# A change to a kernel

A Trainium2 kernel in Tile. Each change is traced through the code before it is run; then its result is given, and at the end why.

## The inputs

From the reference program:

~~~python
kernel_name = 'mk_adaln_d1_jaxref_r4_ee8f5a'
_drawn_inputs = setup_inputs
def setup_inputs(seed: int=0):
    np.random.seed(seed)
    _w = jnp.asarray
    def _L0_attn_setup():
        import jax, jax.numpy as jnp
        import numpy as np
        DIM = 256
        HEADS = 16
        HEAD_DIM = DIM // HEADS
        SCALE = float(HEAD_DIM ** (-0.25))
        ROPE_BASE = 10000.0
        def apply_rope(x):
            B, N, H, D = x.shape
            half = D // 2
            inv_freq = 1.0 / ROPE_BASE ** (jnp.arange(half, dtype=jnp.float32) / half)
            freqs = jnp.arange(N, dtype=jnp.float32)[:, None] * inv_freq[None, :]
            cos = jnp.cos(freqs)[None, :, None, :].astype(x.dtype)
            sin = jnp.sin(freqs)[None, :, None, :].astype(x.dtype)
            x1, x2 = (x[..., :half], x[..., half:])
            return jnp.concatenate([x1 * cos - x2 * sin, x1 * sin + x2 * cos], axis=-1)
        key = jax.random.key(seed)
        k1, k2, k3 = jax.random.split(key, 3)
        x = jax.random.normal(k1, (4, 1024, DIM), dtype=jnp.float32)
        w_qkv = jax.random.normal(k2, (DIM, 3 * DIM), dtype=jnp.float32) * 0.02
        w_out = jax.random.normal(k3, (DIM, DIM), dtype=jnp.float32) * 0.02
        return {'x': x, 'w_qkv': w_qkv, 'w_out': w_out}
    _L0_attn_in = _L0_attn_setup()
    def _L0_ffn_setup():
        import jax, jax.numpy as jnp
        import numpy as np
        B, S, D, H, E = (2, 512, 256, 1024, 8)
        key = jax.random.key(seed)
        k0, k1, k2, k3 = jax.random.split(key, 4)
        x = jax.random.normal(k0, (B, S, D), dtype=jnp.float32)
        router_w = jax.random.normal(k1, (E, D), dtype=jnp.float32) * 0.02
        w1 = jax.random.normal(k2, (E, D, H), dtype=jnp.float32) * 0.02
        w2 = jax.random.normal(k3, (E, H, D), dtype=jnp.float32) * 0.02
        return {'x': x, 'router_w': router_w, 'w1': w1, 'w2': w2}
    _L0_ffn_in = _L0_ffn_setup()
    _L0_c = _w((lambda *s: np.random.randn(*s).astype(np.float32) * 0.05)(8, 256))
    _L0_wmod = _w((lambda *s: np.random.randn(*s).astype(np.float32) * 0.05)(256, 6 * 256) * 256 ** (-0.5))
    _d = {'L0_attn_x': _L0_attn_in['x'], 'L0_attn_w_qkv': _L0_attn_in['w_qkv'], 'L0_attn_w_out': _L0_attn_in['w_out'], 'L0_ffn_router_w': _L0_ffn_in['router_w'], 'L0_ffn_w1': _L0_ffn_in['w1'], 'L0_ffn_w2': _L0_ffn_in['w2'], 'L0_c': _L0_c, 'L0_wmod': _L0_wmod}
    _x0 = _d['L0_attn_x']
    _d['L0_attn_x'] = jax.random.normal(jax.random.fold_in(jax.random.key(seed), 1), (8, 512, 256), dtype=_x0.dtype)
    del _x0
    return _d
def setup_inputs(seed=0):
    import zlib
    import numpy as np
    out = dict(_drawn_inputs(seed))
    spreads = {}
    factors = {'L0_attn_w_qkv': 8.0,
     'L0_attn_w_out': 8.0,
     'L0_ffn_router_w': 3.299,
     'L0_ffn_w1': 2.946,
     'L0_ffn_w2': 2.867,
     'L0_c': 2.839,
     'L0_wmod': 2.832}
    for name, (base, spread) in spreads.items():
        noise = np.random.default_rng([zlib.crc32(name.encode()), seed]).standard_normal(out[name].shape)
        drawn = base * np.exp(spread * noise) if base else spread * noise
        out[name] = jnp.asarray(drawn.astype(out[name].dtype))
    for name, factor in factors.items():
        out[name] = (out[name] * factor).astype(out[name].dtype)
    return out
~~~

## The kernel

This version passes the check below. Parts that the changes do not touch are left out, as marked.

~~~python
from contextlib import ExitStack
from heapq import heappop, heappush
import concourse.bass as bass
import concourse.tile as tile
from concourse import mybir
from concourse.bass import IndirectOffsetOnAxis, ds, ts
from concourse.masks import make_identity, make_upper_triangular
from concourse._compat import with_exitstack
F32 = mybir.dt.float32
I32 = mybir.dt.int32
AF = mybir.ActivationFunctionType
ALU = mybir.AluOpType
AX = mybir.AxisListType
PSUM = bass.MemoryType.PSUM
DRAM = bass.MemoryType.DRAM
P = 128
HEADS = 16
HD = 16
HALF = HD // 2
Q = 32
PAIR = 2 * HD
GH = P // HD
LN_EPS = 1e-5
FLOOR = 0.25
LARGE = 2.0**96
XS = 4
LEVEL = {
    "open": 0, "early": 0, "middle": 0, "late": 0, "rows": 0, "route": 0, "scatter": 0, "plan": 0
}
TAKE = [(1, 1), (5, 1), (3, 1), (2, 2), (2, 2), (2, 2), (4, 2), (0, 1)]
class Later:
    def __init__(self, tile_, shape, steps, part=None):
        self.tile, self.shape, self.steps, self.part = tile_, list(shape), steps, part
    def _then(self, shape, name, *args, **kw):
        return Later(self.tile, shape, self.steps + [(name, args, kw)], self.part)
    def of(self, part):
        return Later(self.tile, self.shape, self.steps, part)
    def __getitem__(self, index):
# ... lines 39 to 50 left out
    def rearrange(self, pattern, **sizes):
        def terms(side):
            out, group = [], None
            for w in side.replace("(", " ( ").replace(")", " ) ").split():
                if w == "(":
                    group = []
                elif w == ")":
                    out.append(group)
                    group = None
                elif group is not None:
                    group.append(w)
                else:
                    out.append([w])
            return out
        left, right = (terms(s) for s in pattern.split("->"))
        known = dict(sizes)
        for group, n in zip(left, self.shape):
            free = [w for w in group if w not in known]
            for w in group:
                n = n // known[w] if w in known else n
            if free:
                known[free[0]] = n
        shape = []
        for group in right:
            n = 1
            for w in group:
                n *= known[w]
            shape.append(n)
        return self._then(shape, "rearrange", pattern, **sizes)
    def unsqueeze(self, at):
        return self._then(self.shape[:at] + [1] + self.shape[at:], "unsqueeze", at)
    def to_broadcast(self, shape):
        return self._then(shape, "to_broadcast", shape)
    def bitcast(self, dtype):
        return self._then(self.shape, "bitcast", dtype)
    @property
    def free(self):
        n = 1
        for s in self.shape[1:]:
            n *= s
        return n
    def now(self):
        ap = self.tile.now()
        for name, args, kw in self.steps:
            ap = getattr(ap, name)(*args, **kw)
        return ap
def now(a):
    if isinstance(a, Later):
        return a.now()
    if isinstance(a, Place):
        return a.now()
    return a
class Place(Later):
    def __init__(self, pool, shape, dtype, tag, bufs, name):
        Later.__init__(self, self, shape, [])
        self.pool, self.dtype, self.tag, self.bufs, self.name = pool, dtype, tag, bufs, name
        self.ap, self.users, self.left, self.held = None, [], 0, False
        self.writes, self.reads = {}, {}
    def now(self):
        if self.ap is None:
            self.ap = self.pool.tile(
                self.shape, self.dtype, tag=self.tag, name=self.name, bufs=self.bufs
            )
        return self.ap
class Work:
    def __init__(self, at, engine, us, level, give):
        self.at, self.engine, self.us, self.level, self.give = at, engine, us, level, give
        self.behind, self.ahead, self.tiles = set(), [], []
        self.table, self.landing, self.bytes, self.indirect = None, 0.0, 0, False
        self.end = None
    def __lt__(self, other):
        return (self.level, self.at) < (other.level, other.at)
class Plan:
    SIGNAL = 0.2
    NEXT = {"DVE": 0.08, "ACT": 0.1}
    DRAIN = {"PE": 0.16}
    TABLE = 1.3
    RATE = 0.26
    def __init__(self, tc, before=None):
        self.tc, self.works, self.level, self.open = tc, [], 0, None
        self.before = set(before.works) if before else set()
    def tile(self, pool, shape, tag, name, bufs=1, dtype=F32):
        return Place(pool, shape, dtype, tag, bufs, name)
    def do(self, engine, us, give, r=(), w=(), after=(), landing=0.0, mb=0.0, table=None, hold=()):
        work = Work(len(self.works), engine, us, self.level, give)
        work.landing, work.bytes, work.table = landing, mb, table
        self.works.append(work)
        self._uses(work, r, w)
        for h in hold:
            self._use(work, h)
        work.behind |= {a for a in after if a is not None}
        return work
    def _use(self, work, tile_):
        if tile_ not in work.tiles:
            work.tiles.append(tile_)
            tile_.users.append(work)
# ... lines 147 to 167 left out
    def group(self, engine, us, hold=(), w=()):
        return Group(self, engine, us, hold, w)
    def call(self, engine, us, method, out, *args, table=None, **kw):
        reads = [a for a in list(args) + list(kw.values()) if isinstance(a, Later)]
        def give():
            return method(now(out), *[now(a) for a in args], **{k: now(a) for k, a in kw.items()})
        if self.open is not None:
            self.open.add(give, reads, [out])
            return None
        return self.do(engine, us, give, reads, [out], table=table)
    def run(self):
        for w in self.works:
            w.behind -= self.before
            w.waits = len(w.behind)
            for b in w.behind:
                b.ahead.append(w)
# ... lines 184 to 191 left out
        events, table, channel, order, clock = [], None, 0.0, [], 0.0
# ... lines 193 to 261 left out
        self.order = order
        return order
class Group:
    def __init__(self, plan, engine, us, hold, writes):
        self.plan, self.engine, self.us, self.hold = plan, engine, us, hold
        self.gives, self.reads, self.writes = [], [], list(writes)
    def add(self, give, reads, writes):
        self.gives.append(give)
        self.reads += reads
        self.writes += writes
    def __enter__(self):
        self.plan.open = self
        return self
    def __exit__(self, *_):
        self.plan.open = None
        self.work = self.plan.do(
            self.engine, self.us, lambda: [g() for g in self.gives],
            self.reads, self.writes, hold=self.hold,
        )
# ... lines 281 to 295 left out
):
    nc = tc.nc
    B, S, D = x.shape
    E, _, H = w1.shape
    NC = S // P
    KD = D // P
    NH = H // P
    TOK = B * S
    CAP = TOK + P
    ROW = 2 * D + 1 + E
    TID, CW, GATE = D, D + 1, D + 1 + E
# ... lines 307 to 312 left out
    NONE = E * CAP
    SINGLES = E
    PAIRS = (most - taken - SINGLES + 1) // 2
    NB = PAIRS + SINGLES
    FIRST = 2
    LAST = 5
    MORE = SINGLES // 2
    assert PAIRS >= FIRST + E + LAST
    NBMAX = NB
    cpool = ctx.enter_context(tc.tile_pool(name="const", bufs=1))
    wpool = ctx.enter_context(tc.tile_pool(name="experts", bufs=3))
    p1 = ctx.enter_context(tc.tile_pool(name="p1", bufs=1))
    p2 = ctx.enter_context(tc.tile_pool(name="p2", bufs=2))
    pb = ctx.enter_context(tc.tile_pool(name="pb", bufs=3))
    ps = ctx.enter_context(tc.tile_pool(name="ps", bufs=1, space=PSUM))
    dram = ctx.enter_context(tc.tile_pool(name="dram", bufs=1, space=DRAM))
    slots = dram.tile([NONE + 2 * P, ROW], F32, tag="slots", name="slots")
    acc = dram.tile([TOK + 2 * P, D], F32, tag="acc", name="acc")
    modd = dram.tile([B, 4 * D], F32, tag="modd", name="modd")
    SYNC = mybir.DependencyInfo(mybir.DependencyClass.Sync, mybir.DependencyReason.DATA)
    scattered = []
    gathered = []
    added = []
    copied = []
    def apart(inst, others, why):
        for o in others:
            tc.declare_no_dep(inst.ins, o.ins, reason=why)
    def behind(inst, others, why):
        for o in others:
            tc.add_manual_dep(inst.ins, o.ins.name, SYNC, reason=why)
    L = Plan(tc)
    between = cpool.tile([1, 1], F32, tag="between", name="between")
    def bank(name, tag, bufs):
        return L.tile(ps, [P, 512], tag, name, bufs)
    def late_bank(name):
        return bank(name, "late", 4)
    def early_bank(name):
        return bank(name, "early", 3)
    V, A, T, G = nc.vector, nc.scalar, nc.tensor, nc.gpsimd
    def dve(method, out_, *args, us=None, **kw):
        if us is None:
            us = 0.15 + 0.00104 * out_.free
        return L.call("DVE", us, method, out_, *args, **kw)
    def act(out_, in_, func, us=None, **kw):
        if us is None:
            us = 0.22 + 0.00075 * out_.free + (0.1 if "scale" in kw or "bias" in kw else 0.0)
        table = func if func in (AF.Exp, AF.Gelu) else None
        return L.call("ACT", us, A.activation, out_, in_, func, table=table, **kw)
    def pool(method, out_, *args, us=None, **kw):
        if us is None:
            us = 0.12 + 0.0024 * out_.free
        return L.call("POOL", us, method, out_, *args, **kw)
    def copy(out_, in_):
        return L.call("ACT", 0.22 + 0.00075 * out_.free, A.copy, out_, in_)
    def product(out_, a, b, **kw):
        L.call("PE", 0.0, T.matmul, out_, a, b, **kw)
    def turn(out_, in_):
        L.call("PE", 0.0, T.transpose, out_, in_, ident)
    L.level = -100
    cs = L.tile(cpool, [P, KD, B], "cs", "cs")
    wm = [L.tile(wpool, [P, 6 * D], "w1", f"wmod_{k}", 3) for k in range(KD)]
    wqkv = L.tile(cpool, [P, KD, 3 * D], "wqkv", "wqkv_sb")
    ropec, ropes = (L.tile(cpool, [P, NC, HD], f"rope{i}", f"rope{i}_sb") for i in "cs")
    wout = L.tile(cpool, [P, KD, D], "wout", "wout_sb")
    rw = L.tile(cpool, [P, KD, E], "rw", "rw_sb")
    xs = {}
    def load(view, source, mb, after=()):
        L.do(
            "SP", 0.45, lambda: nc.sync.dma_start(out=view.now(), in_=source), w=[view],
            after=after, landing=1.6, mb=mb,
        )
    def load_x(b, cc=None, after=()):
        if b not in xs:
            xs[b] = L.tile(p2, [P, NC, D], "x", f"x_{b}", XS)
        source = x[b].rearrange("(c p) d -> p c d", p=P)
        if cc is None:
            load(xs[b], source, 0.5, after)
        else:
            load(xs[b][:, cc, :].of(cc), source[:, cc, :], 0.125, after)
# ... lines 392 to 406 left out
    ident = cpool.tile([P, P], F32, tag="ident", name="ident")
    make_identity(nc, ident)
    causal = cpool.tile([P, P], F32, tag="causal", name="causal")
    make_upper_triangular(nc, causal, val=1.0, diag=True)
    earlier = cpool.tile([P, P], F32, tag="earlier", name="earlier")
    make_upper_triangular(nc, earlier, val=1.0, diag=False)
    ones = cpool.tile([P, P], F32, tag="ones", name="ones")
    nc.vector.memset(ones, 1.0)
    own = cpool.tile([P, GH, HD], F32, tag="own", name="own")
# ... lines 416 to 424 left out
    parity = cpool.tile([P, 2], F32, tag="parity", name="parity")
# ... lines 426 to 428 left out
    power = cpool.tile([P, NC], F32, tag="power", name="power")
    nc.vector.memset(power, -0.5)
    vzs = []
    for i in range(3):
        vz = L.tile(cpool, [P, HEADS // 2, 4, HD], f"vz{i}", f"vz{i}")
        nc.gpsimd.memset(vz.now(), 0.0)
        vzs.append(vz)
    least = cpool.tile([P, E, E], F32, tag="least", name="least")
    upto = cpool.tile([P, E, E], F32, tag="upto", name="upto")
# ... lines 438 to 444 left out
    def numbers(shape, pattern, base, step, name):
        t = cpool.tile(shape, F32, tag=name, name=name)
        nc.gpsimd.iota(
            t, pattern=pattern, base=base, channel_multiplier=step,
            allow_small_or_imprecise_dtypes=True,
        )
        return t
    first_slot = numbers([P, E], [[CAP, E]], 0, 0, "first_slot")
    first_slots = numbers([P, E], [[CAP, E]], 0, 1, "first_slots")
    which = numbers([P, 2, E], [[1, 2], [0, E]], 0, 0, "which")
# ... lines 455 to 458 left out
    zeros = cpool.tile([P, ROW], F32, tag="zeros", name="zeros")
    nc.vector.memset(zeros, 0.0)
    count = L.tile(cpool, [P, E], "count", "count")
    done = L.tile(cpool, [P, E], "done", "done")
    nc.vector.memset(count.now(), 0.0)
    nc.vector.memset(done.now(), 0.0)
    SA, CA = 0, 1
    rga, rsb, rcb, rgb = range(4)
    modT = L.tile(cpool, [P, 2, KD, B], "modT", "modT")
    modr = L.tile(cpool, [B, 4, D], "modr", "modr")
    def modulation():
# ... lines 470 to 481 left out
        L.level = 0
# ... lines 483 to 492 left out
        sgn, mag = (L.tile(p1, [B, 2, D], t, t) for t in ("sgn", "mag"))
# ... lines 494 to 499 left out
        modded = L.tile(dram, [1, 1], "modded", "modded")
# ... lines 501 to 506 left out
    def moments(xs_, n, name):
        mv = L.tile(p2, [P, n, 2], f"mv{n}", f"mv_{name}", 3)
        for c, x_ in enumerate(xs_):
            st = L.tile(p2, [P, 6], "st", f"st_{name}_{c}", 4)
            dve(V.bn_stats, st, x_, us=0.42)
            dve(V.bn_aggr, mv[:, c, :], st, us=0.17)
        pool(G.tensor_scalar_add, mv[:, :, 1], mv[:, :, 1], LN_EPS)
        pool(G.tensor_tensor, mv[:, :, 1], mv[:, :, 1], power[:, :n], us=0.4 + 0.18 * n, op=ALU.pow)
        return mv
    class Sequence:
        def __init__(self, b):
            self.b, self.x = b, xs[b]
            self.state = self.kv = self.ksum = None
            self.chunks = {}
        def chunk(self, c):
            return self.x[:, c, :].of(c)
    def open_(b, modded):
        q = Sequence(b)
        q.mv, q.nmr = [], []
        for cs_ in [[c] for c in range(NC)] if b == 0 else [list(range(NC))]:
            n = len(cs_)
            mv = moments([q.chunk(c) for c in cs_], n, f"a_{b}_{cs_[0]}")
            nmr = L.tile(p2, [P, n], f"nmr{n}", f"nmr_{b}_{cs_[0]}", 3)
# ... lines 530 to 533 left out
        q.mod = L.tile(p2, [P, 3, D], "mod", f"mod_{b}", 2)
# ... lines 535 to 542 left out
        q.wo = L.tile(p2, [P, KD, D], "wo", f"wo_{b}", 2)
# ... lines 544 to 547 left out
    def early(q, c):
        b, n = q.b, f"{q.b}_{c}"
        xn = L.tile(p2, [P, D], "xn", f"xn_{n}", 2)
        act(xn, q.chunk(c), AF.Identity, us=0.6, bias=q.nmr[c], scale=q.mv[c])
        tp = early_bank(f"tp_{n}")
        hT = L.tile(p2, [P, KD, P], "hT", f"hT_{n}", 2)
# ... lines 554 to 571 left out
        f = L.tile(p2, [P, 2 * D], "f", f"f_{n}", 4)
        t = L.tile(p2, [P, 2 * D], "t", f"t_{n}", 2)
# ... lines 574 to 594 left out
        dve(V.scalar_tensor_tensor, f, f, 0.0, t, op0=ALU.max, op1=ALU.add)
        q.chunks[c] = {"f": f, "vz": vz}
    def middle(q, c):
# ... lines 598 to 600 left out
        qk = L.tile(p2, [P, HEADS, HD], "qk", f"qk_{n}", 2)
# ... lines 602 to 607 left out
        den = L.tile(p2, [P, HEADS, 1], "den", f"den_{n}", 2)
        dve(V.tensor_reduce, den, qk, us=0.42, axis=AX.X, op=ALU.add)
        dve(V.tensor_scalar_max, den, den, 1e-6)
        dve(V.reciprocal, den, den, us=0.25)
# ... lines 612 to 614 left out
        elif c < NC - 1:
            nxt = L.tile(p2, [P, D], "ksum", f"ksum_{n}", 2)
# ... lines 617 to 619 left out
        qT = L.tile(p2, [P, KD, P], "qT", f"qT_{n}", 2)
        kT = L.tile(p2, [P, 2, KD, P], "kT", f"kT_{n}", 2)
# ... lines 622 to 631 left out
    def late(q, c):
# ... lines 633 to 635 left out
        sms = [L.tile(p2, [P, 4, P], "sm", f"sm_{n}_{r}", 4) for r in range(4)]
# ... lines 637 to 649 left out
        if c < NC - 1:
            st_ps = late_bank(f"st_ps_{n}")
            kv = L.tile(p2, [P, KD, PAIR], "kv", f"kv_{n}", 2)
# ... lines 653 to 666 left out
            nxt = L.tile(p2, [P, KD, 4, PAIR], "state", f"state_{n}", 2)
# ... lines 668 to 675 left out
        oT = L.tile(p2, [P, D], "oT", f"oT_{n}", 2)
# ... lines 677 to 703 left out
    def rows_of(q, c, modded):
        b, n = q.b, f"{q.b}_{c}"
        if c == 0:
            q.row = L.tile(p2, [P, NC, ROW], "row", f"row_{b}", 3)
            q.logits = L.tile(p2, [P, NC, E], "logits", f"logits_{b}", 2)
            L.do(
# ... lines 710 to 713 left out
                ),
                r=[modded], w=[q.row.of("gate")], landing=2.5, mb=0.5,
            )
        row = q.row[:, c, :D].of(c)
        mv = moments([q.chunk(c)], 1, f"f_{n}")
        dve(
# ... lines 720 to 727 left out
        rT = L.tile(p2, [P, KD, P], "rT", f"rT_{n}", 2)
        with L.group("PE", 0.23, hold=[rT]):
            for k in range(KD):
                turn(t_ps[:, ts(k, P)], row[:, ts(k, P)])
        copy(rT.rearrange("p k s -> p (k s)"), t_ps[:, :D])
        l_ps = late_bank(f"l_ps_{n}")
        with L.group("PE", 0.4):
            for k in range(KD):
                product(
                    l_ps[:, :E], rT[:, k, :], rw[:, k, :], start=(k == 0), stop=(k == KD - 1)
                )
        copy(q.logits[:, c, :].of(c), l_ps[:, :E])
    def route(q):
        b, row = q.b, q.row
        def small(shape, tag, dtype=F32):
            return L.tile(p1, shape, tag, f"{tag}_{b}", 1, dtype)
# ... lines 744 to 746 left out
        dve(V.tensor_reduce, red, l3, us=0.18, axis=AX.X, op=ALU.max)
        dve(V.tensor_sub, pr, l3, red.to_broadcast([P, NC, E]))
        act(pr, pr, AF.Exp)
        dve(V.tensor_reduce, red, pr, us=0.18, axis=AX.X, op=ALU.add)
# ... lines 751 to 755 left out
        gt = small([P, NC, E, E], "gt")
        rank = small([P, NC, E], "rank")
        mine = pr.unsqueeze(3).to_broadcast([P, NC, E, E])
        others = pr.unsqueeze(2).to_broadcast([P, NC, E, E])
        dve(V.tensor_sub, gt, others, mine)
        dve(
            V.tensor_tensor, gt, gt, least.unsqueeze(1).to_broadcast([P, NC, E, E]), op=ALU.is_gt
        )
        dve(V.tensor_reduce, rank, gt, us=0.42, axis=AX.X, op=ALU.add)
        dve(V.scalar_tensor_tensor, pr, rank, 2.0, pr, op0=ALU.is_lt, op1=ALU.mult)
        is_in = small([P, NC, E], "is_in")
        first = small([P, NC, 2, E], "first")
        dve(V.tensor_single_scalar, is_in, rank, 2.0, op=ALU.is_lt)
        at_ps = early_bank(f"at_ps_{b}")
        with L.group("PE", 1.05):
            product(
                at_ps[:, : NC * E], earlier, is_in.rearrange("p c e -> p (c e)"),
                start=True, stop=False, skip_group_check=True,
            )
            for c in range(NC):
                product(
                    at_ps[:, (c + 1) * E : (NC + 1) * E].rearrange("p (c e) -> p c e", e=E),
                    ones, is_in[:, c, :].unsqueeze(1).to_broadcast([P, NC - c, E]),
                    start=False, stop=(c == NC - 1), skip_group_check=True,
                )
        dve(V.tensor_reduce, red, pr, us=0.18, axis=AX.X, op=ALU.add)
        dve(V.tensor_scalar_add, red, red, 1e-9 * LARGE)
        dve(V.reciprocal, red, red)
        dve(V.tensor_mul, row[:, :, CW:GATE].of("cw"), pr, red.to_broadcast([P, NC, E]))
        L.do(
            "POOL", 0.15,
            lambda: G.iota(
                row.now()[:, :, TID:CW].bitcast(I32), pattern=[[P, NC], [0, 1]], base=b * S,
                channel_multiplier=1,
            ),
            w=[row.of("tid")],
        )
        dve(
            V.tensor_tensor, first, rank.unsqueeze(2).to_broadcast([P, NC, 2, E]),
            which.unsqueeze(1).to_broadcast([P, NC, 2, E]), op=ALU.is_equal,
        )
        begin = small([P, E], "begin")
        at = small([P, NC, E], "at")
        where = small([P, NC, 2], "where")
        slot = L.tile(p2, [P, NC, 2], "slot", f"slot_{b}", 2, I32)
        dve(V.tensor_add, begin, count, first_slot)
        dve(
            V.tensor_add, at, at_ps[:, : NC * E].rearrange("p (c e) -> p c e", e=E),
            begin.unsqueeze(1).to_broadcast([P, NC, E]),
        )
        dve(V.tensor_mul, first, first, at.unsqueeze(2).to_broadcast([P, NC, 2, E]))
        dve(V.tensor_reduce, where, first, us=0.21, axis=AX.X, op=ALU.add)
        dve(V.tensor_copy, slot, where)
        dve(V.tensor_add, count, count, at_ps[:, NC * E : (NC + 1) * E])
        q.scatters = []
        def scatter(c, j):
            s = nc.gpsimd.indirect_dma_start(
                out=slots, out_offset=IndirectOffsetOnAxis(ap=slot.now()[:, c, j : j + 1], axis=0),
                in_=row.now()[:, c, :], in_offset=None,
                bounds_check=NONE - 1, oob_is_err=False,
            )
            apart(s, scattered + cleared, "a slot is of one pair of token and expert")
            apart(s, gathered, "blocks that are read are full by then")
            scattered.append(s)
        L.level += LEVEL["scatter"]
        for c in range(NC):
            for j in range(2):
                q.scatters.append(
                    L.do(
                        "POOL", 1.29, lambda c=c, j=j: scatter(c, j), r=[slot, row], landing=2.0,
                        mb=0.27,
                    )
                )
                q.scatters[-1].indirect = True
    def spans(small, n, tag):
        sums = small([P, E, E], "sums")
        end, begin = small([P, E], f"end{tag}"), small([P, E], f"begin{tag}")
        dve(V.tensor_mul, sums, upto, n.unsqueeze(1).to_broadcast([P, E, E]))
        dve(V.tensor_reduce, end, sums, us=0.21, axis=AX.X, op=ALU.add)
        dve(V.tensor_sub, begin, end, n)
        return begin, end
    def within(small, i_th, begin, end, out_):
        nb = out_.shape[1]
        past = small([P, nb, E], "past")
        i_th = i_th.to_broadcast([P, nb, E])
        dve(
            V.tensor_tensor, past, end.unsqueeze(1).to_broadcast([P, nb, E]), i_th, op=ALU.is_le
        )
        dve(
            V.tensor_tensor, out_, begin.unsqueeze(1).to_broadcast([P, nb, E]), i_th, op=ALU.is_le
        )
        dve(V.tensor_sub, out_, out_, past)
    def of_expert(small, mask, values, out_):
        nb = mask.shape[1]
        part = small([P, nb, E], "part")
        dve(V.tensor_mul, part, mask, values.unsqueeze(1).to_broadcast([P, nb, E]))
        dve(V.tensor_reduce, out_, part, us=0.2, axis=AX.X, op=ALU.add)
    class Block:
        def __init__(self, name, nt, i, is_of, expert_i, slot, seen):
            self.n, self.nt, self.i = name, nt, i
            self.is_of, self.expert_i, self.slot, self.seen = is_of, expert_i, slot, seen
            self.held, self.at_end = None, False
    def small_of(b):
        def small(shape, tag, dtype=F32):
            return L.tile(p1, shape, f"plan_{tag}_{shape[1]}", f"plan_{tag}_{b}", 1, dtype)
        return small
    def whole_numbers(small, values, shift, tag, add=0.0):
        i_ = small(values.shape, f"{tag}_i", I32)
        out_ = small(values.shape, tag)
        dve(V.tensor_scalar_add, i_, values, add)
        dve(V.tensor_single_scalar, i_, i_, shift, op=ALU.arith_shift_right)
        dve(V.tensor_copy, out_, i_)
        return out_
    def places(small, b, nb, is_of, at, pool_bufs):
        expert = small([P, nb, 1], "expert")
        of_expert(small, is_of, nth[:, :E], expert)
        expert_i = L.tile(pb, [P, nb, 1], f"expert_i_{nb}", f"expert_i_{b}", pool_bufs, I32)
        dve(V.tensor_copy, expert_i, expert)
        slot_f = small([P, nb, 1], "slot_f")
        dve(V.scalar_tensor_tensor, slot_f, expert, float(CAP), at, op0=ALU.mult, op1=ALU.add)
        return expert_i, slot_f
    def plan(b, scatters):
        (nb, units), small = TAKE[b], small_of(b)
# ... lines 879 to 886 left out
        is_of = L.tile(pb, [P, nb, E], f"is_of_{nb}", f"is_of_{b}", 3)
# ... lines 888 to 890 left out
        dve(V.scalar_tensor_tensor, at, i_th, float(units), at, op0=ALU.mult, op1=ALU.add)
        dve(V.tensor_scalar_mul, at, at, float(P))
        expert_i, slot_f = places(small, b, nb, is_of, at, 3)
        slot = L.tile(pb, [P, nb, 1], f"from_slot_{nb}", f"from_slot_{b}", 3, I32)
# ... lines 895 to 897 left out
        dve(V.scalar_tensor_tensor, done, begun, float(units), done, op0=ALU.mult, op1=ALU.add)
# ... lines 899 to 902 left out
    def plan_rest(scatters):
        small = small_of(B)
# ... lines 905 to 909 left out
        dve(V.scalar_tensor_tensor, part, pairs, 0.5, odd, op0=ALU.is_gt, op1=ALU.is_gt)
# ... lines 911 to 916 left out
        dve(V.scalar_tensor_tensor, tail, full, 2.0, done, op0=ALU.mult, op1=ALU.add)
        dve(V.scalar_tensor_tensor, base, begin_f, -2.0, done, op0=ALU.mult, op1=ALU.add)
        is_of = L.tile(pb, [P, NB, E], "is_of_rest", "is_of_rest", 1)
# ... lines 920 to 942 left out
        over = small([P, SINGLES, 1], "over")
# ... lines 944 to 952 left out
        dve(V.tensor_single_scalar, over, over, 0.0, op=ALU.is_ge)
        dve(V.tensor_mul, is_of[:, st], is_of[:, st], over.to_broadcast([P, SINGLES, E]))
        of_expert(small, is_of, base, at)
        one = small([P, NB, 1], "one")
        dve(V.tensor_reduce, one, is_of, us=0.25, axis=AX.X, op=ALU.add)
        dve(V.scalar_tensor_tensor, full_th, full_th, 2.0, half, op0=ALU.mult, op1=ALU.add)
# ... lines 959 to 965 left out
        held = L.tile(pb, [P, NB, 1], "held", "held", 1)
        of_expert(small, is_of, count, held)
        dve(V.tensor_sub, held, held, at)
        dve(V.tensor_reduce, one, is_of, us=0.25, axis=AX.X, op=ALU.add)
        dve(V.scalar_tensor_tensor, slot_f, slot_f, -float(NONE), one, op0=ALU.add, op1=ALU.mult)
        slot = L.tile(pb, [P, NB, 1], "slot_rest", "slot_rest", 1, I32)
# ... lines 972 to 975 left out
        def zero(e):
            z = nc.gpsimd.indirect_dma_start(
                out=slots, out_offset=IndirectOffsetOnAxis(ap=ends_i.now()[:, e : e + 1], axis=0),
                in_=zeros, in_offset=None, bounds_check=NONE - 1, oob_is_err=False,
            )
            apart(z, scattered + cleared + zeroed, "no token comes there, nor other zeros")
            apart(z, gathered, "full units end before")
            zeroed.append(z)
            return z
# ... lines 985 to 998 left out
        more_i = L.tile(pb, [P, 1], "more_i", "more_i", 1, I32)
# ... lines 1000 to 1010 left out
        def __init__(self):
            self.todo, self.fetched, self.turned, self.pending, self.ending = [], [], [], None, None
            self.k = 0
            self.adds = []
            self.copies = None
    X = Expert()
    TOP = -50
    def fetch(block):
        n, nt = block.n, block.nt
        L.level = TOP
        w1_sb = L.tile(wpool, [P, KD, H], "w1", f"w1_{n}", 3)
        w2_sb = L.tile(wpool, [P, NH, D], "w2", f"w2_{n}", 3)
        sx = L.tile(pb, [P, 8, KD, Q], "sx", f"sx_{n}", 3)
        r = L.tile(pb, [P, 2, ROW - D], "r", f"r_{n}", 3)
        reg = {}
        def weights1():
            reg["e"] = nc.sync.value_load(block.expert_i.now(), min_val=0, max_val=E - 1)
            parts = w1[ds(reg["e"], 1)].rearrange("o (q k c) h -> k (o q) c h", k=KD, c=Q)
            for k in range(KD):
                nc.sync.dma_start(out=w1_sb.now()[:, k, :], in_=parts[k])
        def weights2():
            nc.sync.dma_start(
                out=w2_sb.now(), in_=w2[ds(reg["e"], 1)].rearrange("o (n p) d -> p (o n) d", p=P)
            )
        def rows():
            at = nc.sync.value_load(block.slot.now(), min_val=0, max_val=NONE)
            rows_ = slots[ds(at, nt * P), :]
            needed = [g for w in block.seen for g in w.given]
            parts = [
                (
# ... lines 1041 to 1046 left out
            for out_, in_ in parts:
                got = nc.sync.dma_start(out=out_, in_=in_)
                behind(got, needed, "the rows of a block come before it")
                apart(got, [s for s in scattered if s not in needed], "those are of later blocks")
                gathered.append(got)
        L.do("SP", 0.6, weights1, r=[block.expert_i], w=[w1_sb], landing=2.0, mb=1.0)
        L.do("SP", 0.4, weights2, r=[block.expert_i], w=[w2_sb], landing=2.0, mb=1.0)
        L.do("SP", 1.0, rows, r=[block.slot], w=[sx, r], after=block.seen, landing=2.0, mb=0.35 * nt)
        return block, w1_sb, w2_sb, sx, r
    def turn_rows(fetched):
        block, w1_sb, w2_sb, sx, r = fetched
        n, nt = block.n, block.nt
        L.level = TOP
        rest = block.held is not None
        xT = L.tile(pb, [P, KD, 2 * P], "xT", f"xT_{n}", 2)
        dve(
# ... lines 1063 to 1065 left out
        cw = L.tile(pb, [P, 2, 1], "cw", f"cw_{n}", 3)
        cwe = L.tile(pb, [P, 2, E], "cwe", f"cwe_{n}", 3)
        dve(
            V.tensor_mul, cwe[:, :nt], r[:, :nt, CW - D : GATE - D],
            block.is_of.unsqueeze(1).to_broadcast([P, nt, E]),
        )
        dve(V.tensor_reduce, cw[:, :nt], cwe[:, :nt], us=0.17, axis=AX.X, op=ALU.add)
        to = L.tile(pb, [P, 2], "to", f"to_{n}", 3, I32)
        dve(V.tensor_copy, to[:, :nt], r[:, :nt, TID - D].bitcast(I32))
        if rest:
            empty = L.tile(pb, [P, 2], "empty", f"empty_{n}", 3, I32)
            instead = L.tile(pb, [P, 2], "instead", f"instead_{n}", 3, I32)
            dve(
                V.tensor_tensor, empty[:, :nt], block.held[:, block.i, :].to_broadcast([P, nt]),
                place[:, :nt], op=ALU.is_le,
            )
            fits = block.at_end and nt == 2
            dve(V.tensor_copy, instead[:, :nt], (place if fits else beyond)[:, :nt])
            L.call(
                "DVE", 0.17,
                lambda o, m, d: V.copy_predicated(out=o, mask=m, data=d),
                to[:, :nt], empty[:, :nt], instead[:, :nt],
            )
        return block, w1_sb, w2_sb, xT, cw, to, r
    def second(y_ps, w2_sb, nt, group, n_groups, each, g, level):
        L.level = level
        with L.group("PE", 0.433 * each * nt):
            for t in range(nt):
                for i in range(each):
                    product(
                        y_ps[:, ts(t, D)], g[:, i * nt * P + t * P : i * nt * P + (t + 1) * P],
                        w2_sb[:, each * group + i, :],
                        start=(group == 0 and i == 0 and t == 0),
                        stop=(group == n_groups - 1 and i == each - 1), skip_group_check=True,
                    )
    def finish(block, cw, to, r, y_ps):
        n, nt = block.n, block.nt
        L.level = TOP
        y = L.tile(pb, [P, 2, D], "y", f"y_{n}", 2)
        for t in range(nt):
            dve(
                V.scalar_tensor_tensor, y[:, t, :].of(t), y_ps[:, ts(t, D)], cw[:, t, :],
                r[:, t, GATE - D :], us=0.48, op0=ALU.mult, op1=ALU.mult,
            )
        if block.at_end and X.copies is None:
            def give(b):
                s = nc.sync.dma_start(out=out[b], in_=acc[ts(b, S), :])
                behind(s, added, "the sums are complete up to here")
                copied.append(s)
            X.copies = [
                L.do("SP", 0.5, lambda b=b: give(b), after=X.adds, landing=3.0, mb=0.5)
                for b in range(B)
            ]
        after = X.adds[-2:] + X.stores[-1:] + (X.copies or [])
        def add():
            halves = []
            for t in range(nt):
                if t:
                    nc.gpsimd.memset(between, 0.0)
                s = nc.gpsimd.indirect_dma_start(
                    out=out.rearrange("b s d -> (b s) d") if block.at_end else acc,
                    out_offset=IndirectOffsetOnAxis(ap=to.now()[:, t : t + 1], axis=0),
                    in_=y.now()[:, t, :], in_offset=None, compute_op=ALU.add,
                    bounds_check=TOK - 1 if block.at_end else TOK + 2 * P - 1,
                    oob_is_err=nt == 2 or not block.at_end,
                )
                apart(s, halves, "a token comes to an expert once")
                behind(s, added[-1:], "one addition to a token after the other")
                if block.at_end:
                    behind(s, copied, "and after the sums so far")
                halves.append(s)
            added.extend(halves)
        X.adds.append(
            L.do("POOL", 1.85 * nt, add, r=[to, y], after=after, landing=2.0, mb=0.13 * nt)
        )
        X.adds[-1].indirect = True
    X.stores = []
    def experts(blocks):
        X.todo += blocks
        while len(X.fetched) < 2 and X.todo:
            X.fetched.append(fetch(X.todo.pop(0)))
        while X.fetched or X.turned:
            if not X.turned:
                X.turned.append(turn_rows(X.fetched.pop(0)))
            block, w1_sb, w2_sb, xT, cw, to, r = X.turned.pop(0)
            nt, n = block.nt, block.n
            w = nt * P
            each = 4 // nt
            groups = NH // each
            level = 1000 + X.k
            X.k += 1
            rest = block.held is not None
            y_ps = bank(f"y_ps_{n}", "y", 1)
            for j in range(groups):
                L.level = level
                h_ps = late_bank(f"h_ps_{n}_{j}") if rest else early_bank(f"h_ps_{n}_{j}")
                g = L.tile(pb, [P, 4 * P], "g", f"g_{n}_{j}", 3)
                with L.group("PE", 0.2165 * each * KD * nt, hold=[g]):
                    for i in range(each):
                        for k in range(KD):
                            product(
                                h_ps[:, i * w : (i + 1) * w], w1_sb[:, k, ts(each * j + i, P)],
                                xT[:, k, :w], start=(k == 0), stop=(k == KD - 1),
                            )
                L.level = TOP
                act(g, h_ps, AF.Gelu, us=0.6)
                if X.pending is not None:
                    second(*X.pending)
                if X.ending is not None and j == 0:
                    finish(*X.ending)
                    X.ending = None
                X.pending = (y_ps, w2_sb, nt, j, groups, each, g, level)
                if j == 0 and X.todo:
                    X.fetched.append(fetch(X.todo.pop(0)))
                if j == groups - 2 and X.fetched:
                    X.turned.append(turn_rows(X.fetched.pop(0)))
            X.ending = (block, cw, to, r, y_ps)
    modded, modded_ = modulation()
    cleared = []
    def clear(rows):
        cleared.append(nc.sync.dma_start(out=rows, in_=zeros[:, : rows.shape[1]]))
    L.level = 1
    for i in range(2):
        for t, at in ((acc, TOK), (slots, NONE)):
            L.do(
                "SP", 0.5, lambda t=t, at=at, i=i: clear(t[at + i * P : at + (i + 1) * P, :]),
                after=[modded_], landing=3.0, mb=0.2,
            )
    seqs = {}
    for b in range(B):
        if b not in xs:
            L.level = 4 * b - 12
            load_x(b, after=[X.stores[b - XS]] if b >= XS else ())
        L.level = 4 * b + LEVEL["open"]
        q = seqs[b] = open_(b, modded)
        for c in range(NC):
            for part, does in (("early", early), ("middle", middle), ("late", late)):
                L.level = 4 * b + c + LEVEL[part]
                does(q, c)
            L.level = 4 * b + c + LEVEL["rows"]
            rows_of(q, c, modded)
        def store(b=b, q=q):
            s = nc.sync.dma_start(
                out=acc[ts(b, S), :].rearrange("(c p) d -> p c d", p=P), in_=q.x.now()
            )
            apart(s, added, "those are of earlier sequences")
        L.level = 4 * b + 3 + LEVEL["route"]
        X.stores.append(L.do("SP", 0.5, store, r=[q.x], landing=3.0, mb=0.5))
        route(q)
        if TAKE[b][0]:
            L.level = 4 * b + 3 + LEVEL["plan"]
            blocks = plan(b, q.scatters)
            experts(blocks)
    L.level = 4 * B
    blocks, others, more_i = plan_rest(q.scatters)
    def all_of(blocks):
        experts(blocks)
        second(*X.pending)
        finish(*X.ending)
        X.pending = X.ending = None
    def give_out():
        L.run()
        indirect = False
        for w in L.order:
            if w.engine == "POOL":
                if indirect and w.indirect:
                    nc.gpsimd.memset(between, 0.0)
                indirect = w.indirect
            given = w.give()
            w.given = [g for g in (given if isinstance(given, list) else [given]) if g is not None]
    all_of(blocks)
    engines = {q.engine for q in (nc.tensor, nc.vector, nc.scalar, nc.sync, nc.gpsimd)}
    with tc.manual_schedule(engines=engines):
        give_out()
        any_more = nc.values_load(more_i.now()[:1, :1], min_val=0, max_val=SINGLES)
        L = Plan(tc, L)
        with tc.If(any_more > 0):
            all_of(others)
            give_out()
_OUTS = [((8, 512, 256), "float32")]
def kernel(**inputs):
# ... lines 1247 to 1268 left out
    }
    nc = _bacc.Bacc("TRN2", target_bir_lowering=False, num_devices=1)
    arrays, args = {}, []
    for name, a in given.items():
        a = _np.ascontiguousarray(a)
        arrays[f"in_{name}_dram"] = a
        args.append(nc.dram_tensor(f"in_{name}_dram", a.shape, _mybir.dt.from_np(a.dtype), kind="ExternalInput").ap())
    for i, (shape, dtype) in enumerate(_OUTS):
        dt = _mybir.dt.from_np(_np.dtype(dtype))
        args.append(nc.dram_tensor(f"out_{i}_dram", shape, dt, kind="ExternalOutput").ap())
# ... lines 1279 to 1284 left out
~~~

## The check

Each version is built for the chip and then run in the instruction-level simulator with its race detector on. The run must end, and the outputs must be finite and agree with the reference within bounds. A version can fail by a data race, a semaphore race, a deadlock, NaN or inf, wrong values, a read of memory that it has not written, or a refusal by the build. The simulator fills memory that was never written with NaN and refuses most reads of bytes that still belong to an earlier tile. Tile gives a tile its slot at its first write; tiles of one tag take their slots in the order in which the code first writes them, while other ready work may be reordered; a deadlock over slots is found when the kernel is built.

## Change 1, to the kernel above

~~~diff
--- before.py
+++ after.py
@@ -766,18 +766,20 @@
         is_in = small([P, NC, E], "is_in")
         first = small([P, NC, 2, E], "first")
         dve(V.tensor_single_scalar, is_in, rank, 2.0, op=ALU.is_lt)
+        up_to = small([P, NC, E], "up_to")
+        dve(V.tensor_single_scalar, up_to, rank, 2.0, op=ALU.is_lt)
+        for c in range(1, NC):
+            dve(V.tensor_add, up_to[:, c, :], up_to[:, c - 1, :], up_to[:, c, :])
         at_ps = early_bank(f"at_ps_{b}")
-        with L.group("PE", 1.05):
+        with L.group("PE", 0.45):
             product(
                 at_ps[:, : NC * E], earlier, is_in.rearrange("p c e -> p (c e)"),
                 start=True, stop=False, skip_group_check=True,
             )
-            for c in range(NC):
-                product(
-                    at_ps[:, (c + 1) * E : (NC + 1) * E].rearrange("p (c e) -> p c e", e=E),
-                    ones, is_in[:, c, :].unsqueeze(1).to_broadcast([P, NC - c, E]),
-                    start=False, stop=(c == NC - 1), skip_group_check=True,
-                )
+            product(
+                at_ps[:, E : (NC + 1) * E], ones, up_to.rearrange("p c e -> p (c e)"),
+                start=False, stop=True, skip_group_check=True,
+            )
         dve(V.tensor_reduce, red, pr, us=0.18, axis=AX.X, op=ALU.add)
         dve(V.tensor_scalar_add, red, red, 1e-9 * LARGE)
         dve(V.reciprocal, red, red)
@@ -1087,24 +1089,26 @@
                 to[:, :nt], empty[:, :nt], instead[:, :nt],
             )
         return block, w1_sb, w2_sb, xT, cw, to, r
-    def second(y_ps, w2_sb, nt, group, n_groups, each, g, level):
+    def second(y_ps, w2_sb, nt, group, n_groups, each, g, level, apart_=False):
         L.level = level
-        with L.group("PE", 0.433 * each * nt):
-            for t in range(nt):
-                for i in range(each):
-                    product(
-                        y_ps[:, ts(t, D)], g[:, i * nt * P + t * P : i * nt * P + (t + 1) * P],
-                        w2_sb[:, each * group + i, :],
-                        start=(group == 0 and i == 0 and t == 0),
-                        stop=(group == n_groups - 1 and i == each - 1), skip_group_check=True,
-                    )
-    def finish(block, cw, to, r, y_ps):
+        for halves in [[t] for t in range(nt)] if apart_ else [range(nt)]:
+            with L.group("PE", 0.433 * each * len(halves)):
+                for t in halves:
+                    for i in range(each):
+                        product(
+                            y_ps[:, ts(t, D)].of(t),
+                            g[:, i * nt * P + t * P : i * nt * P + (t + 1) * P],
+                            w2_sb[:, each * group + i, :],
+                            start=(group == 0 and i == 0 and t == 0),
+                            stop=(group == n_groups - 1 and i == each - 1), skip_group_check=True,
+                        )
+    def finish(block, cw, to, r, y_ps, apart_=False):
         n, nt = block.n, block.nt
         L.level = TOP
         y = L.tile(pb, [P, 2, D], "y", f"y_{n}", 2)
         for t in range(nt):
             dve(
-                V.scalar_tensor_tensor, y[:, t, :].of(t), y_ps[:, ts(t, D)], cw[:, t, :],
+                V.scalar_tensor_tensor, y[:, t, :].of(t), y_ps[:, ts(t, D)].of(t), cw[:, t, :],
                 r[:, t, GATE - D :], us=0.48, op0=ALU.mult, op1=ALU.mult,
             )
         if block.at_end and X.copies is None:
@@ -1117,9 +1121,10 @@
                 for b in range(B)
             ]
         after = X.adds[-2:] + X.stores[-1:] + (X.copies or [])
-        def add():
-            halves = []
-            for t in range(nt):
+        halves = []
+        def add(which):
+            made = []
+            for t in which:
                 if t:
                     nc.gpsimd.memset(between, 0.0)
                 s = nc.gpsimd.indirect_dma_start(
@@ -1130,15 +1135,28 @@
                     oob_is_err=nt == 2 or not block.at_end,
                 )
                 apart(s, halves, "a token comes to an expert once")
-                behind(s, added[-1:], "one addition to a token after the other")
+                behind(s, before_, "one addition to a token after the other")
                 if block.at_end:
                     behind(s, copied, "and after the sums so far")
                 halves.append(s)
-            added.extend(halves)
-        X.adds.append(
-            L.do("POOL", 1.85 * nt, add, r=[to, y], after=after, landing=2.0, mb=0.13 * nt)
-        )
-        X.adds[-1].indirect = True
+                made.append(s)
+            if which[-1] == nt - 1:
+                added.extend(halves)
+            return made
+        before_ = []
+        def add_first(which):
+            before_.extend(added[-1:])
+            return add(which)
+        for which in [[t] for t in range(nt)] if apart_ else [range(nt)]:
+            first = which[0] == 0
+            X.adds.append(
+                L.do(
+                    "POOL", 1.85 * len(which), lambda w=which, f=first: (add_first if f else add)(w),
+                    r=[to] + [y[:, t, :].of(t) for t in which], after=after if first else (),
+                    landing=2.0, mb=0.13 * len(which),
+                )
+            )
+            X.adds[-1].indirect = first
     X.stores = []
     def experts(blocks):
         X.todo += blocks
@@ -1220,8 +1238,8 @@
     blocks, others, more_i = plan_rest(q.scatters)
     def all_of(blocks):
         experts(blocks)
-        second(*X.pending)
-        finish(*X.ending)
+        second(*X.pending, apart_=True)
+        finish(*X.ending, apart_=True)
         X.pending = X.ending = None
     def give_out():
         L.run()
~~~

### Trace

1. The hunks.
- Hunk 1, `route`: new SBUF tile `up_to` [128, 4, 8] in `p1`, written on DVE; the four `ones` matmuls into `at_ps` (tag "early") become one over columns 8 to 39.
- Hunk 2, `second` and `finish`: `apart_` splits the last PE group by half; `y_ps` (tag "y", one bank) slices get `.of(t)`.
- Hunk 3: `halves` moves out of `add`, which takes `which`.
- Hunk 4: `behind(s, before_, ...)` replaces `added[-1:]`; one POOL work per half under `apart_`; `after` and `indirect` go to the first only; reads narrow to `y[:, t, :].of(t)`.
- Hunk 5: `all_of` passes `apart_=True` for its last block.

2. Values of `up_to`. NC = 512/128 = 4, E = 8. `tensor_single_scalar(up_to, rank, 2.0, is_lt)` writes all 32 columns, equal to `is_in`. Trip c=1 gives in0+in1, c=2 adds in2, c=3 adds in3. The old code added the column sums of `is_in[:, c]` into blocks c+1 to 4, so block m held the sum over c < m. The new matmul writes `up_to[:, m-1]` summed over partitions into block m, the same sum. The values are small integers, exact in fp32. The three adds read what the previous DVE instruction wrote; Tile tracks these on one tile, both inputs start at partition 0, and the output aliases the second input exactly.

3. Written-bits of `at_ps`. The first matmul has `start=True`: it clears the bank's bits and sets columns 0 to 31. The second covers columns 8 to 39. Is the mix legal? The Trainium skill, "PSUM — Partial Sum Buffer", states that a matmul without the first flag adds where the bit is set and overwrites where it is clear, element by element. Columns 8 to 31 add and 32 to 39 overwrite, which is what `count` needs from `at_ps[:, NC * E : (NC + 1) * E]`. Forty columns fit the bank. `up_to` costs 128 bytes per partition; the space sum is skipped.

4. `second` with `apart_`. For nt=2: each = 2, groups = 8/2 = 4, and the split call has group = 3. `start` needs group 0, so all four matmuls accumulate; half 0 goes to columns 0 to 255, half 1 to 256 to 511. The same page says matmuls start and complete in program order, and the halves touch disjoint columns, so either order gives the same sums. For nt=1 the list is `[[0]]`, one group as before.

5. Bank "y" shared by PE and DVE. With `.of(t)`, the plan may place the DVE read of half 0 before the matmuls of half 1, in one bank. `_uses` and `run` are left out. The real operands are slices of one PSUM tile, and Tile serializes any pair of two engines on one bank within a tensor, so the read and the matmuls are ordered whichever is emitted first. Can the read of half 0 precede its writes? The writes carry `.of(0)` and the read carries `.of(0)`, the same part name. The start matmul (group 0, t=0) clears bits for the whole bank, and it sits in one `Group` with the first t=1 matmuls, since only the last group is split. The accumulation stands.

6. `add` without `apart_`. `which = range(nt)`, `first` is true, `add_first` copies `added[-1:]` into `before_` at give time. In the old code `added` did not change inside the loop either, so both halves wait on the same DMA as before. `which[-1] == nt - 1` extends `added`. The work now returns `made` where it returned None; `give_out` accepts a list. These blocks are unchanged.

7. `add` split, order of the two works. Work 1 has `after=()` and reads `to` and `y.of(1)`. If it were given before work 0, `before_` would be empty, and `added` would receive only half 1. Can that happen? Both works have level TOP, and `__lt__` compares `(level, at)`, so work 0 wins when both are ready. Work 0 waits also on `X.adds[-2:]`, `X.stores[-1:]` and `X.copies`. The scheduling loop of `run` is left out. By the printed costs, the last block's PE work is 4 × (0.87 + 1.73) ≈ 10.4 µs, while the previous block's add, issued from `finish` at j=0 of this block, costs 3.7 + 2.0 µs. It would land before `y.of(0)` is ready, unless adds are backed up behind the eight copies (0.5 µs each, landing 3.0). `y.of(1)` comes one PE group and one DVE op after `y.of(0)`. The margin favours work 0 first but no line forces it.

8. What guards half 1 if the order flips? With `at_end`, `behind(s, copied, ...)` could see an incomplete `copied` list. The scatter writes `out` (or `acc`), and `apart` removes only the edge among `halves`. Tile's own tracking on the same DRAM tensor orders it after the writes emitted earlier, but a copy emitted later would overwrite the addition. Copies are made at the first `at_end` block; `LAST = 5` and the unprinted part of `plan_rest` decide how early that is. If several blocks are `at_end`, the copies are long given.

9. Work 0 before work 1, real dependencies. Half 0 waits on `before_` and `copied`. Half 1 waits on the same lists, and is declared apart from half 0, as in the old loop; `memset(between)` still comes under `if t:`. `indirect = False` on work 1 only drops a second memset in `give_out`. Between the two DMAs other instructions may now be emitted; on POOL the last block has no later scatter. The reads of `y` and `to` are tile reads that Tile orders after their DVE writes.

10. The `tc.If` part. After work 1 with `indirect` false, the next `give_out` starts with `indirect = False`, as it did before. The first add inside waits on `added[-1:]`, half 1 only, as in the old code, where `added[-1]` was also the last half; half 0 has no `apart` towards later blocks. `X.adds[-2:]` now names two halves of one block, and both are removed by `w.behind -= self.before`. The last block of `others` splits the same way, or with nt=1 runs `add_first([0])` alone.

11. Weighing. The routing change gives equal values under the written-bit rule, and no certain fault appears. The riskiest new access is the half-1 scatter with `after=()`; it is closed by `behind(s, before_, ...)` and `behind(s, copied, ...)` when work 0 is given first, which equal level and lower `at` favour. The next risk is the DVE read of bank "y" between the two PE groups, ordered by Tile's bank tracking. Both are possible faults at most, so the version should pass.

Verdict before the run: it passes the check (chance of passing: 77 in 100).

### Result

The version failed with a data race.

~~~text
RaceCondition: Single-core race (core 0)
READ(slots_75) without proper synchronization with prior op WRITE(slots_75) that updates DMASW1_49 to 32, but this READ only waited on DMASW1_49 >= 16. Both are SDMA packets (numbered per (queue, engine) ring, over the whole run, in the order their producers registered them): prior is packet #9 on SWDGE queue 0 (qPoolDynamic) engine 0; current is packets on HWDGE queue of SP (qSPDynamicHW) engines 0,1,2,3,4,5,6,7,8,9,10,11,12,13,14,15 (#55 on engine 0): different DMA queues, and nothing but a waited semaphore orders packets across queues. Remedy: wait the earlier DMA's semaphore before issuing [cut]
Prior Instruction I-1920 :  PL DMACopy out=[dt.float32@slots_75_set:[[521, 34048], [1, 521]]] in=[dt.float32@row_1_149_set:[[2084, 128], [1, 521]], dt.int32@slot_1_1875_set+1:[[8, 128], [1, 1]], R[Pool_val_33791_1918]] queue=qPoolDynamic mode=Copy oob_is_err=False cce_op=AluOpType.bypass single_packet=False ant_dge_precooked=False  update:S[DMASW1_49]+=16
Current Instruction I-2454 :  SP DMACopy wait:S[DMAHW7_49]>=96 out=[dt.float32@sx_1_0_2452_set:[[512, 32], [64, 4], [1, 64]], R64[SP_bcreg0_lo:SP_bcreg0_hi]] in=[dt.float32@slots_75_set:R[SP_tmp_11711][[521, 32], [16672, 4], [1, 64]], R64[SP_bcreg0_lo:SP_bcreg0_hi]] queue=qSPDynamicHW mode=Copy oob_is_err=True cce_op=AluOpType.bypass single_packet=False ant_dge_precooked=True  update:S[DMAHW7_49]+=16
~~~

## Trying a fix

The SP read of `slots` into `sx_1_0` follows the second scatter of sequence 1 (`row_1`, `slot_1` column 1). That write raises DMASW1 to 32; the read is covered only to 16, and the remedy text is cut. In `rows`, the ordering must come from `needed`, built from `w.given`. But `scatter` ends with `scattered.append(s)` and returns None, so `give_out` stores an empty list for every scatter. `behind` then adds nothing, and `apart` removes Tile's own edges to all scatters. The earlier version likely had cover from other waits of SP, such as gate loads that reuse a `row` slot. The one matmul and new DVE work in `route`, with cost 0.45, likely shifted that order. A repair can return the DMA, so that the read waits for it; restoring the old route would only restore chance.

~~~diff
--- before.py
+++ after.py
@@ -820,4 +820,5 @@
             apart(s, gathered, "blocks that are read are full by then")
             scattered.append(s)
+            return s
         L.level += LEVEL["scatter"]
         for c in range(NC):
~~~

Each scatter work now carries its DMA, so `needed` likely holds the eight of the block's sequence, and the SP read waits for DMASW1 at 32. Older sequences are covered where SP read their blocks earlier. The plan already places rows after `block.seen`, so no cycle should arise, and no space is added. Risks are an older scatter still declared apart without a covering wait, and the loosely ordered second half in `finish`, which matters only if a last block has two tiles. Chance of passing: 77 in 100.

The patched version passed the check.

The run confirms that returning the DMA from `scatter` removes the race, in the simulator only; it was not run on a chip. The patch cures the fault and gives up no part of the change, only an unsafe overlap of load and scatter. The gate loads as earlier cover, the cover for older sequences, and the eight scatters in `block.seen` are guesses at left-out lines. That the new work in `route` shifted the schedule is also inferred. No run tested hunk 1 alone. The second add work with `after=()` is another place to mend.

## Why change 1 failed

The deciding rule is in the Trainium skill, "DMA: Bandwidth & Descriptors": a DMA that reads what an earlier DMA wrote must be issued after a wait on that DMA's completion semaphore. `after=block.seen` orders only the emission. No printed line protected the pair before the change; an incidental chain of waits likely did. On a chip, the load could take slot rows before they land.

The trace in hindsight. No step visited `scatter` or `rows`. Step 1 omitted the cost change from 1.05 to 0.45, and steps 2 and 3 checked hunk 1 for values, tile dependencies, written-bits and the fit in the bank, but not for its effect on the schedule, although the kernel removes dependencies by hand.

Step 6 came closest: "The work now returns `made` where it returned None; `give_out` accepts a list." Following `w.given` to its one printed reader, `needed` in `rows`, would have shown that `zero` ends in `return z` while `scatter` returns nothing. The printed code shows the missing wait, but not which schedule exposes it.

Step 7 miscounted. With nt=2, which it takes for the last block, each group of `w1` matmuls costs 0.2165 × 2 × 2 × 2 = 1.73, not 0.87, so the block's PE work is 4 × (1.73 + 1.73) ≈ 13.9 µs, not 10.4. The flip feared in steps 7 and 8 is not what the message reports; the patched version keeps that loose order, and the pass does not prove it safe for other schedules. Step 11 ranked the half-1 scatter and the bank "y" read as the riskiest accesses, left out the loads from `slots`, and so expected a pass.

To carry over. When a change alters costs or instruction counts in a hand-scheduled kernel that uses `declare_no_dep`, check every removed edge between two accesses that can touch the same bytes and of which at least one writes, in unchanged code too. Confirm that the list meant to restore the wait is really filled.
